# A change to a kernel

A Trainium2 kernel in raw Bass. Each change is traced through the code before it is run; then its result is given, and at the end why.

## The inputs

From the reference program:

~~~python
kernel_name = 'mk_early_fusion_d1_tok_img2048_r4_c209aa'
~~~

The reference program's inputs, by name, type and shape:

~~~text
x: float32 [8, 192, 64, 2]
txt: float32 [8, 128, 512]
L0_tok_log_dt: float32 [192]
L0_tok_B_ri: float32 [192, 64, 2]
L0_tok_inv_A_real: float32 [192, 64]
L0_tok_A_imag: float32 [192, 64]
L0_attn_Wq: float32 [512, 512]
L0_attn_Wk: float32 [512, 128]
L0_attn_Wv: float32 [512, 128]
L0_attn_Wo: float32 [512, 512]
L0_ffn_w1: float32 [2048, 512]
L0_ffn_b1: float32 [2048]
L0_ffn_w2: float32 [512, 2048]
L0_ffn_b2: float32 [512]
~~~

## The kernel

This version passes the check below. Parts that the changes do not touch are left out, as marked.

~~~python
from contextlib import ExitStack
import numpy as np
import concourse.bass as bass
from concourse import mybir
from concourse.alu_op_type import AluOpType as ALU
ACT = mybir.ActivationFunctionType
AX = mybir.AxisListType
F32 = mybir.dt.float32
BF16 = mybir.dt.bfloat16
P = 128
BATCH, TOK, TXT, D = 8, 192, 128, 512
SEQ = TOK + TXT
NS = 64
HEADS, KV, DK = 32, 8, 16
GQ = HEADS // KV
INNER = 2048
KC = D // P
# ... lines 18 to 30 left out
def spread(ap, axis, n):
    ap = ap.unsqueeze(axis)
    shape = list(ap.shape)
    shape[axis] = n
    return ap.to_broadcast(shape)
class Chain:
    def __init__(self, engine, sem, base=0):
        self.engine, self.sem, self.k, self.base = engine, sem, 0, base
# ... lines 39 to 57 left out
def state_space_tables(nc, env, x, log_dt, B_ri, inv_A, A_imag, masks_d, cols):
    colA, colA2, colB, colB2, colY1, colY2, C1, C2 = cols
    HN = 2 * NS
    with ExitStack() as ctx:
        sb = lambda n, s, d=F32: ctx.enter_context(nc.sbuf_tensor(n, s, d))
        sem = lambda n: ctx.enter_context(nc.semaphore(n))
# ... lines 64 to 85 left out
        S = lambda i: small[:, i, :]
# ... lines 87 to 113 left out
        def _(pool):
# ... lines 115 to 117 left out
            nc.gpsimd.tensor_copy(env["identb"][:, :], ident[:, :])
# ... lines 119 to 141 left out
        def _(dve):
# ... lines 143 to 261 left out
            twice = lambda ap: spread(kt(ap), 2, 2)
# ... lines 263 to 272 left out
            g_r, g_i = spread(S(GR), 1, LV), spread(S(GI), 1, LV)
# ... lines 274 to 308 left out
def state_space_rows(nc, env, cols, hrows):
# ... lines 310 to 312 left out
    with ExitStack() as ctx:
        sb = lambda n, s, d=F32: ctx.enter_context(nc.sbuf_tensor(n, s, d))
        sem = lambda n: ctx.enter_context(nc.semaphore(n))
# ... lines 316 to 323 left out
        def factors(pair, c):
            h = slice(c * HC, (c + 1) * HC)
            a, b = pair
            if a is C1 or a is C2:
                return (spread(a[:, :, h].rearrange("p k h -> p h k"), 3, LV),
                        spread(b[:, :, h].rearrange("p k h -> p h k"), 2, LV))
            return (spread(a[:, :, h].rearrange("p k h -> p h k"), 2, LV),
                    spread(b[:, :, h].rearrange("p k h -> p h k"), 3, LV))
# ... lines 332 to 403 left out
def batch_pairs(engine, body, count=BATCH):
    for slot in range(2):
        body(slot, 0, slot)
    with engine.Fori(1, count // 2) as i:
        for slot in range(2):
# ... lines 409 to 411 left out
        self.engine, self.sem, self.per = engine, sem, None
# ... lines 413 to 422 left out
def weights(nc, env, Wq, Wk, Wv, Wo, w1, b1, w2, b2, txt, hrows):
    with ExitStack() as ctx:
        sb = lambda n, s, d=F32: ctx.enter_context(nc.sbuf_tensor(n, s, d))
        sem = lambda n: ctx.enter_context(nc.semaphore(n))
# ... lines 427 to 433 left out
        identb = env["identb"]
# ... lines 435 to 453 left out
        def splits():
            for w, (src, n) in enumerate(((Wq, D), (Wk, KV * DK), (Wv, KV * DK), (Wo, D))):
# ... lines 456 to 472 left out
        def _(sp):
            for w, (src, n) in enumerate(((Wq, D), (Wk, KV * DK), (Wv, KV * DK), (Wo, D))):
# ... lines 475 to 524 left out
        def _(pe):
            for u in range(U):
# ... lines 527 to 529 left out
                for j in range(KC):
                    last = nc.tensor.transpose(psw[u % 4][:, j, :], wsign[:, u % RING, j * P:(j + 1) * P], identb[:, :])
# ... lines 532 to 535 left out
def project(nc, env, hrows, qscr, kscr):
    NT = 3
    with ExitStack() as ctx:
        sb = lambda n, s, d=F32: ctx.enter_context(nc.sbuf_tensor(n, s, d))
        sem = lambda n: ctx.enter_context(nc.semaphore(n))
# ... lines 541 to 596 left out
        def _(dve):
# ... lines 598 to 600 left out
            def body(n, i, slot):
# ... lines 602 to 620 left out
                for u in range(UN):
# ... lines 622 to 626 left out
                    E, O = psE[2 * b][0:r, 0:SEQ], psE[2 * b + 1][0:r, 0:SEQ]
# ... lines 628 to 630 left out
            batch_pairs(dve, body)
        @block.gpsimd
        def _(pool):
            pool.wait_ge(s_zc, 1)
            def body(n, i, slot):
                pool.wait_ge(s_ve, n + 1)
                nc.gpsimd.tensor_tensor(rstd[:, :], ve[:, :], half[:, :], ALU.pow).then_inc(s_rs, 1)
                for u in range(UN):
                    r = P if u < 2 else 64
                    b = (3 * slot + u) % 2
                    pool.wait_ge(s_m, 4 * (UN * n + u) + 4)
                    if not (isinstance(n, int) and n == 0 and u == 0):
                        pool.wait_ge(s_rl, UN * n + u)
                    nc.gpsimd.tensor_tensor(rot[0:r, 0, 0, :], m[0:r, b, 0, :], m[0:r, b, 1, :], ALU.subtract).then_inc(s_rot, 1)
                    nc.gpsimd.tensor_tensor(rot[0:r, 0, 1, :], m[0:r, b, 2, :], m[0:r, b, 3, :], ALU.add).then_inc(s_rot, 1)
                    pool.wait_ge(s_rh, UN * n + u + 1)
                    nc.gpsimd.tensor_tensor(parts[0:r, u % 2, 1], rot[0:r, 0], parts[0:r, u % 2, 0], ALU.subtract).then_inc(s_rl, 1)
            batch_pairs(pool, body)
        @block.scalar
        def _(act):
            def body(n, i, slot):
                for k in range(KC):
                    act.wait_ge(s_t, KC * n + k + 1)
                    if k == 0 and (not isinstance(n, int) or n >= 2):
                        act.wait_ge(s_qk, UN * (n - 1))
                        act.wait_ge(s_v, n - 1)
                    nc.scalar.copy(zh[:, slot, k, :], psT[k % 2][:, 0:SEQ]).then_inc(s_zh, 1)
                for u in range(UN):
                    r = P if u < 2 else 64
                    act.wait_ge(s_rot, 2 * (UN * n + u) + 2)
                    ps = u % 2
                    if not isinstance(n, int) or n >= 1 or u == 2:
                        act.wait_ge(s_st[ps], (128 * n if u == 0 else 64 * n if u == 1 else 128 * n + 64))
                    nc.scalar.copy(parts[0:r, ps, 0], rot[0:r, 0]).then_inc(s_rh, 1)
                act.wait_ge(s_v, n + 1)
                nc.scalar.copy(V[:, n], psV[:, 0:3 * P].rearrange("p (t g d) -> p t g d", t=3, g=KV)).then_inc(s_vout, 1)
            batch_pairs(act, body)
        @block.tensor
        def _(pe):
            def body(n, i, slot):
                pe.wait_ge(s_z, n + 1)
                for k in range(KC):
                    if not (isinstance(n, int) and n == 0 and k < 2):
                        pe.wait_ge(s_zl, KC * n + k - 1)
                    for t in range(NT):
                        r = P if t < 2 else 64
                        last = nc.tensor.transpose(psT[k % 2][:, t * P:t * P + r], Z[0:r, t, k * P:(k + 1) * P], ident[0:r, 0:r])
                    last.then_inc(s_t, 1)
                pe.wait_ge(s_zh, KC * n + KC)
                pe.wait_ge(s_zl, KC * n + KC)
                H, L = zh[:, slot], zl[:, slot]
                for u in range(UN):
                    r = P if u < 2 else 64
                    b = (3 * slot + u) % 2
                    if not (isinstance(n, int) and n == 0 and u < 2):
                        pe.wait_ge(s_m, 4 * (UN * n + u) - 4)
                    for eo in range(2):
                        w = (lambda t, k: t[:, k, u, eo, :]) if u < 2 else (lambda t, k: t[:, k, 0, eo, :])
                        wh, wl = (env["wqh"], env["wql"]) if u < 2 else (env["wkh"], env["wkl"])
                        for k in range(KC):
                            o = psE[2 * b + eo][0:r, 0:SEQ]
                            nc.tensor.matmul(o, w(wh, k), H[:, k, :], start=(k == 0), stop=False)
                            nc.tensor.matmul(o, w(wh, k), L[:, k, :], start=False, stop=False)
                            last = nc.tensor.matmul(o, w(wl, k), H[:, k, :], start=False, stop=(k == KC - 1))
                    last.then_inc(s_qk, 1)
                if not isinstance(n, int) or n >= 1:
                    pe.wait_ge(s_vout, n)
                for t, (r, p0) in enumerate(((P, 0), (P, 0), (64, 0), (64, 64))):
                    c = min(t, 2)
                    tok = slice(c * P, c * P + r)
                    o = psV[p0:p0 + r, c * P:c * P + P]
                    for k in range(KC):
                        nc.tensor.matmul(o, H[:, k, tok], env["wvh"][:, k, :], start=(k == 0), stop=False)
                        nc.tensor.matmul(o, H[:, k, tok], env["wvl"][:, k, :], start=False, stop=False)
                        last = nc.tensor.matmul(o, L[:, k, tok], env["wvh"][:, k, :], start=False, stop=(k == KC - 1))
                last.then_inc(s_v, 1)
            batch_pairs(pe, body)
def attention(nc, env, hrows, qscr, kscr, mscr, h1):
    NT = 3
    EXTRAS = (0, 0, 0, 0, 0, 2, 1, 2)
# ... lines 711 to 719 stand in the diff
        mx2 = sb("mx2", [P, HEADS // 2])
        mh = sb("mh", [P, 2, 2, HEADS], BF16)
        mh2 = sb("mh2", [P, 2, HEADS // 2], BF16)
        mT, mT2 = sb("mT", [2 * HEADS, 2 * P], BF16), sb("mT2", [HEADS, P], BF16)
        prob = sb("prob", [P, 2, GQ, 512])
        prob2 = sb("prob2", [P, 2, 8, 64])
        O = sb("O", [P, KV, NT * P])
        rinv = sb("rinv", [P, 2, NT, 16])
        keep = sb("keep", [P, 2])
        att = sb("att", [P, NT, D])
        ah, al = sb("ah", [P, KC, SEQ], BF16), sb("al", [P, KC, SEQ], BF16)
        psM = [ctx.enter_context(nc.psum_tensor(f"psM{i}", [P, 512], F32)) for i in range(2)]
        psS = [ctx.enter_context(nc.psum_tensor(f"psS{i}", [P, 2, 512], F32)) for i in range(2)]
        psP = ctx.enter_context(nc.psum_tensor("psP", [P, 8, 64], F32))
        psO = ctx.enter_context(nc.psum_tensor("psO", [P, 512], F32))
        V, ident, identb, hide, hide2, hideT, hideT2 = (env[n] for n in ("V", "ident", "identb", "hide", "hide2", "hideT", "hideT2"))
        s_zero, s_clear, s_ozero = [sem(f"s_stack_cleared{i}") for i in range(2)], sem("s_v_cleared"), sem("s_o_cleared")
        s_x = [sem(f"s_x2_{i}") for i in range(2)]
        s_wo, s_res = sem("s_wo"), sem("s_residual")
        s_in = [sem(f"s_in{i}") for i in range(2)]
        s_mrow = [sem(f"s_mrow{i}") for i in range(2)]
        s_mst, s_mt = sem("s_m_stored"), sem("s_m_turned")
        s_use, s_free = sem("s_small_bank_full"), sem("s_small_bank_free")
        s_kk, s_exp, s_k2, s_e2 = sem("s_scores"), sem("s_exp"), sem("s_scores2"), sem("s_exp2")
        s_pv, s_o = sem("s_pv"), sem("s_o_out")
        s_split, s_norm, s_ah, s_vn = sem("s_split_steps"), sem("s_norm_steps"), sem("s_ah"), sem("s_vn")
        s_hst = [sem(f"s_h1_stored{i}") for i in range(2)]
        block = ctx.enter_context(nc.Block())
        LOADS = 6
        def first(n, k=1):
            return isinstance(n, int) and n < k
        def over_batches(engine, body):
            for n in range(2):
                body(n, 0, n)
            with engine.Fori(1, BATCH // 2 - 1) as i:
                for slot in range(2):
                    body(2 * i + slot, i, slot)
            for n in range(BATCH - 2, BATCH):
                body(n, n // 2, n % 2)
        last = lambda n: isinstance(n, int) and n == BATCH - 1
        PRE, PER = 5 * KV + 1, 5 * KV + 1 + sum(EXTRAS) + 5
        def uses(n, j):
            return j if first(n, 0) else PRE + PER * n + j
        def maxima_at(n, g):
            return 5 * g if first(n, 0) else (0 if last(n) else 5 * g) + sum(EXTRAS[:g])
        def extras_at(n, g):
            return maxima_at(n, g) + (0 if last(n) else 5)
        def turn_at(n):
            return maxima_at(n, KV)
        def tail_at(n):
            return maxima_at(n, KV) + (0 if last(n) else 1)
        def output_use(n, half, t):
            return tail_at(n) + t if half else (extras_at(n, 5) + t if t < 2 else extras_at(n, 6))
        def back_use(n, k):
            return extras_at(n, 7) + k if k < 2 else tail_at(n) + NT + k - 2
        @block.sync
        def _(sp):
# ... lines 777 to 783 stand in the diff
                kv = kscr[n].rearrange("h r e p t -> (r e p) h t")
                for dst, src in ((q[0:32], qv), (q[32:48], qv[0:16]), (km[0:16], kv[0:16]), (km[16:48], kv),
                                 (ke[0:16], kv[0:16]), (ke[16:48], kv)):
                    sp.dma_start(dst, src).then_inc(s_in[slot], 16)
            def load_rows(n, i, slot):
                if not first(n, 2):
                    sp.wait_ge(s_hst[slot], 32 * i)
                sp.dma_start(X[:, slot, 0:2, :], hrows[n, 0:2 * P, :].rearrange("(t p) d -> p t d", p=P)).then_inc(s_x[slot], 16)
                sp.dma_start(X[0:64, slot, 2, :], hrows[n, 2 * P:SEQ, :]).then_inc(s_x[slot], 16)
            def rows(n, i, slot):
                sp.wait_ge(s_free, uses(n - 1, turn_at(n - 1) + 1))
                sp.dma_start(mscr[n].rearrange("r h t -> (r h) t")[:, 0:2 * P], mT[:, :]).then_inc(s_mst, 16)
                sp.dma_start(mscr[n].rearrange("r (g e) t -> (r g) e t", e=2)[:, :, 2 * P:SEQ],
                             mT2[:, :].rearrange("p (e t) -> p e t", e=2)).then_inc(s_mst, 16)
                sp.wait_ge(s_mst, 32 * n + 32)
                sp.dma_start(qs[slot][48:50], mscr[n]).then_inc(s_mrow[slot], 16)
            def store(n, i, slot):
                sp.wait_ge(s_res, NT * n + NT)
                sp.dma_start(h1[n, 0:2 * P, :].rearrange("(t p) d -> p t d", p=P), X[:, slot, 0:2, :]).then_inc(s_hst[slot], 16)
                sp.dma_start(h1[n, 2 * P:SEQ, :], X[0:64, slot, 2, :]).then_inc(s_hst[slot], 16)
            def around(n, i, slot):
                load(n + 2, i + 1, slot)
                rows(n + 1, i + slot, 1 - slot)
                store(n, i, slot)
                load_rows(n + 2, i + 1, slot)
            for slot in range(2):
                load(slot, 0, slot)
                load_rows(slot, 0, slot)
            rows(0, 0, 0)
            for slot in range(2):
                around(slot, 0, slot)
            with sp.Fori(1, BATCH // 2 - 1) as i:
                for slot in range(2):
                    around(2 * i + slot, i, slot)
            rows(BATCH - 1, BATCH // 2 - 1, 1)
            for slot in range(2):
                store(BATCH - 2 + slot, BATCH // 2 - 1, slot)
            for slot in range(2):
                sp.wait_ge(s_hst[slot], 32 * BATCH // 2)
# ... lines 823 to 829 stand in the diff
            nc.gpsimd.memset(Vn[:, :, 0:2, :, DK:2 * DK], 1.0).then_inc(s_clear, 1)
            nc.gpsimd.memset(Vn[:, :, 2:4, :, :], 0.0).then_inc(s_clear, 1)
            pool.wait_ge(s_clear, 3)
            nc.gpsimd.memset(Vn[0:64, :, 2, :, DK:2 * DK], 1.0).then_inc(s_clear, 1)
            nc.gpsimd.memset(Vn[64:P, :, 3, :, DK:2 * DK], 1.0).then_inc(s_clear, 1)
            nc.gpsimd.memset(keep[0:64, 0:1], 1.0).then_inc(s_clear, 1)
            nc.gpsimd.memset(keep[64:P, 1:2], 1.0).then_inc(s_clear, 1)
            pool.wait_ge(s_clear, 7)
        @block.tensor
        def _(pe):
            def bank(n, j, slot):
                if not (isinstance(n, int) and uses(n, j) < 2):
# ... lines 842 to 848 stand in the diff
                        nc.tensor.matmul(o[:, h * P:h * P + P], q[:, GQ * g + h, 0:P], k[:, g, 0:P], start=(h == 0), stop=False, skip_group_check=True)
                    nc.tensor.matmul(o[:, :].rearrange("p (h k) -> p h k", h=GQ), identb[:, :], spread(hide, 1, GQ), start=False, stop=True, skip_group_check=True).then_inc(s_use, 1)
                    return
                head = GQ * g + 2 * ((unit - 1) % 2)
                if unit < 3:
                    for h in range(2):
                        nc.tensor.matmul(o[:, h * 2 * P:(h + 1) * 2 * P], q[:, head + h, P:2 * P], k[:, g, 0:2 * P],
                                         start=(h == 0), stop=False, skip_group_check=True)
# ... lines 857 to 866 stand in the diff
                nc.tensor.transpose(o[0:HEADS, 2 * P:3 * P], mh2[:, :, :].rearrange("p r h -> p (r h)"), identb[:, :])
                for t in range(2):
                    last_mm = nc.tensor.transpose(o[0:2 * HEADS, t * P:(t + 1) * P], mh[:, t].rearrange("p r h -> p (r h)"), identb[:, :])
                last_mm.then_inc(s_use, 1)
            def turn_outputs(n, half, t, slot):
                pe.wait_ge(s_o, KV * n + 4 * half + 4)
                o = bank(n, output_use(n, half, t), slot)
                for c in range(4):
                    last_mm = nc.tensor.transpose(o[:, c * P:(c + 1) * P], O[:, 4 * half + c, t * P:(t + 1) * P], ident[:, :])
                last_mm.then_inc(s_use, 1)
            def turn_back(n, k, slot):
                pe.wait_ge(s_free, uses(n, output_use(n, k // 2, NT - 1)) + 1)
                o = bank(n, back_use(n, k), slot)
                for t in range(NT):
                    r = P if t < 2 else 64
                    last_mm = nc.tensor.transpose(o[:, t * P:t * P + r], att[0:r, t, k * P:(k + 1) * P], ident[0:r, 0:r])
                last_mm.then_inc(s_use, 1)
            def output_product(n, half):
                pe.wait_ge(s_free, uses(n, back_use(n, 2 * half + 1)) + 1)
                if half == 0:
                    pe.wait_ge(s_exp, 2 * KV * (n + 1))
                for t in range(NT):
                    r = P if t < 2 else 64
                    tok = slice(t * P, t * P + r)
                    o = psS[t // 2][0:r, t % 2, :]
                    for k in (2 * half, 2 * half + 1):
                        nc.tensor.matmul(o, ah[:, k, tok], env["woh"][:, k, :], start=(k == 0), stop=False)
                        nc.tensor.matmul(o, ah[:, k, tok], env["wol"][:, k, :], start=False, stop=False)
                        last_mm = nc.tensor.matmul(o, al[:, k, tok], env["woh"][:, k, :], start=False, stop=(k == KC - 1))
# ... lines 896 to 902 stand in the diff
                if g == 0 and not first(n):
                    pe.wait_ge(s_res, NT * n)
                for h in range(2):
                    o = psS[pair][:, h, :]
                    head = GQ * g + 2 * pair + h
                    nc.tensor.matmul(o[:, 0:SEQ], k[:, g, 0:P], q[:, head, :], start=True, stop=False, skip_group_check=True)
                    nc.tensor.matmul(o[:, SEQ:512], k[:, g, P:2 * P], q[:, head, P:SEQ], start=False, stop=False, skip_group_check=True)
                    for c in (0, SEQ):
# ... lines 911 to 925 stand in the diff
                    if not (first(n) and g == 0):
                        pe.wait_ge(s_o, KV * n + g)
                    pe.wait_ge(s_e2, 2 * n + g // 4 + 1)
                pe.wait_ge(s_exp, 2 * (KV * n + g) + pair + 1)
                for h in (2 * pair, 2 * pair + 1):
                    o = psO[32 * h:32 * h + 32, :]
                    p = prob[:, g % 2, h, :]
                    nc.tensor.matmul(o[:, 0:SEQ], Vn[:, n_slot, 0, g, :], p[:, 0:SEQ], start=True, stop=False, skip_group_check=True)
                    nc.tensor.matmul(o[:, P:SEQ], Vn[:, n_slot, 1, g, :], p[:, SEQ:512], start=False, stop=False, skip_group_check=True)
                    last_mm = nc.tensor.matmul(o[:, 2 * P:SEQ], Vn[:, n_slot, 2 + h % 2, g, :], prob2[:, g // 4, 2 * (g % 4) + h // 2, :],
                                               start=False, stop=True, skip_group_check=True)
                if pair:
                    last_mm.then_inc(s_pv, 1)
            def body(n, i, slot):
                pe.wait_ge(s_mrow[slot], 16 * i + 16)
                pe.wait_ge(s_vn, n + 1)
                if not last(n):
                    pe.wait_ge(s_in[1 - slot], 16 * LOADS * (i + 1 + slot))
                def maxima(g, *units):
                    if not last(n):
                        for unit in units:
                            maximum(n, g, unit, slot)
                for g in range(KV):
                    if g % 4 == 0:
                        scores2(n, g // 4, slot)
# ... lines 951 to 961 stand in the diff
                        turn_outputs(n, 0, 0, slot)
                        turn_outputs(n, 0, 1, slot)
                    if g == 6:
                        turn_outputs(n, 0, 2, slot)
                    if g == 7:
                        turn_back(n, 0, slot)
                        turn_back(n, 1, slot)
                for pair in range(2):
                    values(n, KV - 1, pair, slot)
                if not last(n):
                    turn_maxima(n, slot)
                for t in range(NT):
                    turn_outputs(n, 1, t, slot)
                output_product(n, 0)
                for k in (2, 3):
                    turn_back(n, k, slot)
                output_product(n, 1)
            pe.wait_ge(s_in[0], 16 * LOADS)
            for g in range(KV):
                for unit in range(5):
                    maximum(-1, g, unit, 1)
            turn_maxima(-1, 1)
            over_batches(pe, body)
        @block.scalar
        def _(act):
            def exps(n, g):
                for pair in range(2):
                    act.wait_ge(s_kk, 2 * (KV * n + g) + pair + 1)
                    if pair == 0 and not (first(n) and g < 2):
                        act.wait_ge(s_pv, KV * n + g - 1)
                    nc.scalar.activation(prob[:, g % 2, 2 * pair:2 * pair + 2, :], psS[pair][:, :, :], ACT.Exp, scale=DK ** -0.5).then_inc(s_exp, 1)
            def out(n, g):
                act.wait_ge(s_pv, KV * n + g + 1)
                nc.scalar.copy(O[:, g, 0:SEQ], psO[:, 0:SEQ]).then_inc(s_o, 1)
            def parts(n, k, slot):
                act.wait_ge(s_use, uses(n, back_use(n, k)) + 1)
                nc.scalar.copy(ah[:, k, :], psM[(1 + slot + back_use(n, k)) % 2][:, 0:SEQ]).then_inc(s_ah, 1)
            def body(n, i, slot):
                for g in range(KV):
                    if g % 4 == 0:
                        act.wait_ge(s_k2, 2 * n + g // 4 + 1)
                        if not first(n):
                            act.wait_ge(s_pv, KV * (n - 1) + g + 4)
                        nc.scalar.activation(prob2[:, g // 4], psP[:, :, :], ACT.Exp, scale=DK ** -0.5).then_inc(s_e2, 1)
                    exps(n, g)
                    if g:
                        out(n, g - 1)
                for k in range(2):
                    parts(n, k, slot)
                out(n, KV - 1)
                for k in (2, 3):
                    parts(n, k, slot)
            over_batches(act, body)
        @block.vector
        def _(dve):
            split, norm = Steps(dve, s_split), Steps(dve, s_norm)
            def bank(n, j, slot):
                dve.wait_ge(s_use, uses(n, j) + 1)
                return psM[(1 + slot + j) % 2]
            def maximum(n, g, unit, slot=1):
                o = bank(n, maxima_at(n, g) + unit, slot)
                h = GQ * g + 2 * ((unit - 1) % 2)
                if unit == 0:
                    to, of = mx[:, 0, GQ * g:GQ * g + GQ], o[:, :].rearrange("p (h k) -> p h k", h=GQ)
                elif unit < 3:
                    to, of = mx[:, 1, h:h + 2], o[:, :].rearrange("p (h k) -> p h k", h=2)
                else:
                    to, of = mx2[:, h // 2:h // 2 + 1], o[:, 0:SEQ]
                nc.vector.tensor_reduce(to, of, AX.X, ALU.max, negate=True).then_inc(s_free, 1)
            def split_maxima(n, slot=1):
                b = turn_at(n)
                split.begin(n + 1)
                dve.wait_ge(s_free, uses(n, b))
                split.link(nc.vector.tensor_copy(mh[:, :, 0, :], mx[:, :, :]))
                split.link(nc.vector.tensor_copy(mh2[:, 0, :], mx2[:, :]))
                split.wait()
                nc.vector.tensor_tensor(mh[:, :, 1, :], mx[:, :, :], mh[:, :, 0, :], ALU.subtract)
                nc.vector.tensor_tensor(mh2[:, 1, :], mx2[:, :], mh2[:, 0, :], ALU.subtract).then_inc(s_mt, 1)
                split.end()
                o = bank(n, b, slot)[:, :].bitcast(BF16)
                if not (isinstance(n, int) and n < 0):
                    dve.wait_ge(s_mst, 32 * (n + 1))
                nc.vector.tensor_copy(mT[:, :], o[0:2 * HEADS, 0:2 * P])
                nc.vector.tensor_copy(mT2[:, :], o[0:HEADS, 2 * P:3 * P]).then_inc(s_free, 1)
            def place_values(n, slot):
                if not first(n, 2):
                    dve.wait_ge(s_pv, KV * (n - 1))
                nc.vector.tensor_scalar(Vn[:, slot, 0:2, :, 0:DK], V[:, n, 0:2], 1.0, None, ALU.mult)
                for side in range(2):
                    v = nc.vector.tensor_scalar(Vn[:, slot, 2 + side, :, 0:DK], V[:, n, 2], keep[:, side:side + 1], None, ALU.mult)
                v.then_inc(s_vn, 1)
            def normalise(n, half, t, slot):
                r = P if t < 2 else 64
                o = bank(n, output_use(n, half, t), slot)[0:r, :].rearrange("p (h c) -> p h c", c=2 * DK)
                norm.link(nc.vector.reciprocal(rinv[0:r, half, t, :], o[:, :, DK]))
                norm.wait()
                nc.vector.tensor_tensor(att[0:r, t, 256 * half:256 * half + 256].rearrange("p (h d) -> p h d", d=DK),
                                        o[:, :, 0:DK], spread(rinv[0:r, half, t, :], 2, DK), ALU.mult).then_inc(s_free, 1)
            def low_part(n, k, slot):
                o = bank(n, back_use(n, k), slot)
                dve.wait_ge(s_ah, KC * n + k + 1)
                nc.vector.tensor_tensor(al[:, k, :], o[:, 0:SEQ], ah[:, k, :], ALU.subtract).then_inc(s_free, 1)
            def body(n, i, slot):
                norm.begin(n)
                for g in range(KV):
                    if not last(n):
                        for unit in range(5):
                            maximum(n, g, unit, slot)
                    if g == 5:
                        normalise(n, 0, 0, slot)
                        normalise(n, 0, 1, slot)
                    if g == 6:
                        normalise(n, 0, 2, slot)
                    if g == 7:
                        low_part(n, 0, slot)
                        low_part(n, 1, slot)
                if not last(n):
                    split_maxima(n, slot)
                    place_values(n + 1, 1 - slot)
                for t in range(NT):
                    normalise(n, 1, t, slot)
                norm.end()
                for k in (2, 3):
                    low_part(n, k, slot)
                dve.wait_ge(s_x[slot], 32 * i + 32)
                for t in range(NT):
# ... lines 1088 to 1096 stand in the diff
            split_maxima(-1)
            dve.wait_ge(s_clear, 7)
            place_values(0, 0)
            over_batches(dve, body)
def feed_forward(nc, env, h1, out):
    TILES = BATCH * SEQ // P
    Q4 = INNER // 512
    with ExitStack() as ctx:
        sb = lambda n, s, d=F32: ctx.enter_context(nc.sbuf_tensor(n, s, d))
        sem = lambda n: ctx.enter_context(nc.semaphore(n))
        H = sb("H", [P, 2, D])
        z, hb = sb("z3", [P, D]), sb("hb", [P, 2, D])
        gate = sb("gate3", [P, 1])
        stats, mv = sb("stats3", [P, 6]), sb("mv3", [P, 2])
        sc1, sc2 = sb("sc1", [P, 16]), sb("sc2", [P, 2, 16])
        sg1, sg2 = sb("sg1", [P, 2]), sb("sg2", [P, 2])
        az, ag, ss = sb("az", [P, 1]), sb("ag", [P, 2]), sb("ss", [P, 2])
        xq, gq = sb("xq", [P, 2, KC, P], BF16), sb("gq", [P, 2, IC, P], BF16)
        g = sb("g", [P, 2, INNER])
        junk = sb("junk", [P, INNER], BF16)
        y = sb("y", [P, 2, D])
        NUMBERS = (-0.5, -1.0, 1e-5, 1e-6, 1.0 / INNER, D ** -0.5, INNER ** -0.5)
        expo = sb("expo", [P, len(NUMBERS)])
        ROOT, INVERT, EPS_LN, EPS_RMS, PER_INNER, BY_D, BY_INNER = (expo[:, j:j + 1] for j in range(len(NUMBERS)))
        psX = ctx.enter_context(nc.psum_tensor("psX", [P, KC, P], F32))
        psH = [ctx.enter_context(nc.psum_tensor(f"psH{i}", [P, 512], F32)) for i in range(4)]
        psG = [ctx.enter_context(nc.psum_tensor(f"psG{i}", [P, KC, P], F32)) for i in range(2)]
        psY = ctx.enter_context(nc.psum_tensor("psY", [P, 512], F32))
        ident = env["ident"]
        s_h = [sem(f"s_h_in{i}") for i in range(2)]
        s_yst = [sem(f"s_y_stored{i}") for i in range(2)]
        s_c = sem("s_ffn_consts")
        s_d, s_p, s_p1, s_p2 = (sem(n) for n in ("s_ffn_dve_steps", "s_ffn_norm_steps", "s_ffn_scale1_steps", "s_ffn_scale2_steps"))
        (s_ve, s_rstd, s_az, s_sc1, s_q1, s_xt, s_xq, s_f1, s_pre, s_gelu, s_sq, s_ag, s_sc2, s_q2, s_gt, s_gq, s_f2, s_y, s_hb) = (
            sem(n) for n in ("s_ve3", "s_rstd3", "s_az", "s_scale1", "s_q1", "s_xt", "s_xq", "s_f1", "s_pre", "s_gelu", "s_sq", "s_ag",
                             "s_scale2", "s_q2", "s_gt", "s_gq", "s_f2", "s_y", "s_hb"))
        rows_in, rows_out = (t.rearrange("b s d -> (b s) d").rearrange("(n p) d -> n p d", p=P) for t in (h1, out))
        block = ctx.enter_context(nc.Block())
        first = lambda n, k=1: isinstance(n, int) and n < k
        def over_rounds(engine, body):
            def peeled(n):
                body(n, n // 2, n % 2, tuple(0 <= n + d < TILES for d in (2, 1, 0, -1)))
            for n in range(-2, 3):
                peeled(n)
            with engine.Fori(1, TILES // 2 - 2) as i:
                body(2 * i + 1, i, 1, (True,) * 4)
                body(2 * i + 2, i + 1, 0, (True,) * 4)
            for n in range(TILES - 3, TILES + 1):
                peeled(n)
        @block.sync
        def _(sp):
            def load(n, i, slot):
                if not first(n, 2):
                    sp.wait_ge(s_hb, n - 1)
                sp.dma_start(H[:, slot, :], rows_in[n]).then_inc(s_h[slot], 16)
            def body(n, i, slot, tiles):
                if tiles[3]:
                    sp.wait_ge(s_y, n)
                    sp.dma_start(rows_out[n - 1], y[:, 1 - slot, :]).then_inc(s_yst[1 - slot], 16)
                if tiles[0] and not (isinstance(n, int) and n == TILES - 3):
                    load(n + 3, i + 1 + slot, 1 - slot)
            load(0, 0, 0)
            over_rounds(sp, body)
            for slot in range(2):
                sp.wait_ge(s_yst[slot], 16 * TILES // 2)
        @block.vector
        def _(dve):
            ch = Steps(dve, s_d)
            for j, value in enumerate(NUMBERS):
                c = nc.vector.memset(expo[:, j:j + 1], value)
            c.then_inc(s_c, 1)
            def statistics(n, i, slot):
                ch.begin(n)
                dve.wait_ge(s_h[slot], 16 * i + 16)
                ch.link(nc.vector.bn_stats(stats[:, :], H[:, slot, :]))
                ch.wait()
                if not first(n):
                    dve.wait_ge(s_sc1, n)
                nc.vector.memset(gate[:, :], 0.0)
                nc.vector.bn_aggr(mv[:, :], stats[:, :]).then_inc(s_ve, 1)
# ... lines 1177 to 1343 left out
def build(nc, x, txt, log_dt, B_ri, inv_A, A_imag, Wq, Wk, Wv, Wo, w1, b1, w2, b2, rope, masks, out):
    hrows = nc.dram_tensor("hrows", (BATCH, SEQ, D), F32).ap()
    qscr = nc.dram_tensor("qscr", (BATCH, HEADS, 2, 2, DK // 2, SEQ), BF16).ap()
    kscr = nc.dram_tensor("kscr", (BATCH, KV, 2, 2, DK // 2, SEQ), BF16).ap()
    mscr = nc.dram_tensor("mscr", (BATCH, 2, HEADS, SEQ), BF16).ap()
    h1 = nc.dram_tensor("h1", (BATCH, SEQ, D), F32).ap()
    with ExitStack() as ctx:
        sb = lambda n, s, d=F32: ctx.enter_context(nc.sbuf_tensor(n, s, d))
        env = {"ident": sb("ident", [P, P]), "identb": sb("identb", [P, P], BF16)}
        env["masks"], maskb = sb("masks", [P, 3 * P]), sb("maskb", [P, 3 * P], BF16)
        env["maskb"] = maskb
        env["hide"], env["hide2"], env["hideT"], env["hideT2"] = maskb[:, 0:P], maskb[:, P:P + 64], maskb[:, P + 64:2 * P + 64], maskb[:, 2 * P + 64:3 * P]
# ... lines 1356 to 1364 left out
        for n in ("wvh", "wvl"):
            env[n] = sb(n, [P, KC, KV * DK], BF16)
# ... lines 1367 to 1374 left out
        with ExitStack() as c2:
            env["V"] = c2.enter_context(nc.sbuf_tensor("V", [P, BATCH, 3, KV, DK], F32))
# ... lines 1377 to 1400 left out
~~~

## The check

Each version is built for the chip and then run in the instruction-level simulator with its race detector on. The run must end, and the outputs must be finite and agree with the reference within bounds. A version can fail by a data race, a semaphore race, a deadlock, NaN or inf, wrong values, a read of memory that it has not written, or a refusal by the build. The simulator fills memory that was never written with NaN and refuses most reads of bytes that still belong to an earlier tile. The race detector takes semaphore waits and drains, with what follows from them, as order. Queue order serves between TensorE's matmuls and transposes, except in the row-tile case below; on another engine it does not order a compute instruction's write after an earlier compute instruction's read, whatever the distance. It also counts as data races, when nothing orders them, two engines on one PSUM bank and 32-partition quadrant, reads included; two matmuls from different row tiles of one tiling mode into one bank and quadrant; and two Pool instructions in which different Q7 cores both read or both write the same 16 partitions, the cores being counted from each operand's start partition. A wait on an engine's compute instruction covers its earlier compute instructions. Most reads of SBUF or PSUM bytes last written under another tensor's name are refused, padding included.

## Change 1, to the kernel above

~~~diff
--- before.py
+++ after.py
@@ -711,9 +711,9 @@
     with ExitStack() as ctx:
         sb = lambda n, s, d=F32: ctx.enter_context(nc.sbuf_tensor(n, s, d))
         sem = lambda n: ctx.enter_context(nc.semaphore(n))
-        qs = [sb(f"qs{i}", [P, HEADS, SEQ], BF16) for i in range(2)]
-        kmax = [sb(f"kmax{i}", [P, KV, SEQ], BF16) for i in range(2)]
-        kexp = [sb(f"kexp{i}", [P, KV, SEQ], BF16) for i in range(2)]
+        qs = [sb(f"qs{i}", [64, HEADS, SEQ], BF16) for i in range(2)]
+        kmax = [sb(f"kmax{i}", [64, KV, SEQ], BF16) for i in range(2)]
+        kexp = [sb(f"kexp{i}", [64, KV, SEQ], BF16) for i in range(2)]
         Vn = sb("Vn", [P, 2, 4, KV, 2 * DK])
         X = sb("X2", [P, 2, NT, D])
         mx = sb("mx", [P, 2, HEADS])
@@ -777,7 +777,7 @@
             def load(n, i, slot):
                 q, km, ke = qs[slot], kmax[slot], kexp[slot]
                 if first(n, 2):
-                    sp.wait_ge(s_zero[slot], 3)
+                    sp.wait_ge(s_zero[slot], 1)
                 else:
                     sp.wait_ge(s_kk, 2 * KV * (n - 1))
                 qv = qscr[n].rearrange("h r e p t -> (r e p) h t")
@@ -823,7 +823,8 @@
         @block.gpsimd
         def _(pool):
             for i in range(2):
-                nc.gpsimd.memset(kexp[i][:, :, :], 1.0).then_inc(s_zero[i], 1)
+                nc.gpsimd.memset(kexp[i][32:64, :, :], 1.0).then_inc(s_zero[i], 1)
+            pool.wait_ge(s_zero[1], 1)
             nc.gpsimd.memset(O[:, :, SEQ:NT * P], 0.0).then_inc(s_ozero, 1)
             nc.gpsimd.memset(keep[:, :], 0.0).then_inc(s_clear, 1)
             pool.wait_ge(s_ozero, 1)
@@ -842,7 +843,7 @@
                     pe.wait_ge(s_free, uses(n, j) - 1)
                 return psM[(1 + slot + j) % 2]
             def maximum(n, g, unit, slot):
-                q, k = qs[1 - slot], kmax[1 - slot]
+                q, k = qs[1 - slot][0:48], kmax[1 - slot][0:48]
                 o = bank(n, maxima_at(n, g) + unit, slot)
                 if unit == 0:
                     for h in range(GQ):
@@ -857,10 +858,11 @@
                     nc.tensor.matmul(o[:, :].rearrange("p (h k) -> p h k", h=2)[:, :, P:2 * P], identb[:, :],
                                      spread(hide, 1, 2), start=False, stop=True, skip_group_check=True).then_inc(s_use, 1)
                 else:
+                    nc.tensor.matmul(o[:, 2 * P:SEQ], identb[:, :], hide2, start=True, stop=False, skip_group_check=True)
                     for h in range(2):
-                        nc.tensor.matmul(o[64 * h:64 * h + 64, 0:SEQ], q[:, head + h, 2 * P:SEQ], k[:, g, :],
-                                         start=True, stop=False, skip_group_check=True)
-                    nc.tensor.matmul(o[:, 2 * P:SEQ], identb[:, :], hide2, start=False, stop=True, skip_group_check=True).then_inc(s_use, 1)
+                        last_mm = nc.tensor.matmul(o[64 * h:64 * h + 64, 0:SEQ], q[:, head + h, 2 * P:SEQ], k[:, g, :],
+                                                   start=False, stop=(h == 1), skip_group_check=True)
+                    last_mm.then_inc(s_use, 1)
             def turn_maxima(n, slot):
                 pe.wait_ge(s_mt, n + 2)
                 o = bank(n, turn_at(n), slot)[:, :].bitcast(BF16)
@@ -896,7 +898,7 @@
                     if half:
                         last_mm.then_inc(s_wo, 1)
             def scores(n, g, pair, slot):
-                q, k = qs[slot], kexp[slot]
+                q, k = qs[slot][0:50], kexp[slot][0:50]
                 u = 2 * (KV * n + g) + pair
                 if not (first(n) and g == 0):
                     pe.wait_ge(s_exp, u - 1)
@@ -911,15 +913,15 @@
                         last_mm = nc.tensor.matmul(o[:, c:c + P], identb[:, :], hideT, start=False, stop=(c > 0), skip_group_check=True)
                 last_mm.then_inc(s_kk, 1)
             def scores2(n, half, slot):
-                q, k = qs[slot], kexp[slot]
+                q, k = qs[slot][0:50], kexp[slot][0:50]
                 if not (first(n) and half == 0):
                     pe.wait_ge(s_e2, 2 * n + half)
+                nc.tensor.matmul(psP[:, :, :], identb[:, :], spread(hideT2, 1, 8), start=True, stop=False, skip_group_check=True)
                 for j in range(8):
                     for h in range(2):
                         head = 16 * half + 2 * j + h
-                        nc.tensor.matmul(psP[64 * h:64 * h + 64, j, :], k[:, head // GQ, 2 * P:SEQ], q[:, head, 2 * P:SEQ],
-                                         start=(j == 0), stop=False, skip_group_check=True)
-                last_mm = nc.tensor.matmul(psP[:, :, :], identb[:, :], spread(hideT2, 1, 8), start=False, stop=True, skip_group_check=True)
+                        last_mm = nc.tensor.matmul(psP[64 * h:64 * h + 64, j, :], k[:, head // GQ, 2 * P:SEQ], q[:, head, 2 * P:SEQ],
+                                                   start=False, stop=(j == 7), skip_group_check=True)
                 last_mm.then_inc(s_k2, 1)
             def values(n, g, pair, n_slot):
                 if pair == 0:
@@ -951,11 +953,9 @@
                     scores(n, g, 0, slot)
                     maxima(g, 0)
                     scores(n, g, 1, slot)
-                    maxima(g, 1)
+                    maxima(g, 1, 2)
                     if g:
                         values(n, g - 1, 0, slot)
-                    maxima(g, 2)
-                    if g:
                         values(n, g - 1, 1, slot)
                     maxima(g, 3, 4)
                     if g == 5:
@@ -1088,9 +1088,6 @@
                     r = P if t < 2 else 64
                     dve.wait_ge(s_wo, NT * n + t + 1)
                     nc.vector.tensor_tensor(X[0:r, slot, t, :], psS[t // 2][0:r, t % 2, :], X[0:r, slot, t, :], ALU.add).then_inc(s_res, 1)
-            for i in range(2):
-                nc.vector.memset(qs[i][:, :, :].bitcast(F32), 0.0).then_inc(s_zero[i], 1)
-                nc.vector.memset(kmax[i][:, :, :].bitcast(F32), 0.0).then_inc(s_zero[i], 1)
             for g in range(KV):
                 for unit in range(5):
                     maximum(-1, g, unit)
~~~

### Trace

1. The hunks, in order.
   - Allocation: `qs`, `kmax` and `kexp` go from `[P, ...]` to `[64, ...]`.
   - `load`: the wait on `s_zero[slot]` goes from 3 to 1.
   - Pool: the memset covers only `kexp[i][32:64]`, followed by a new `pool.wait_ge(s_zero[1], 1)`.
   - `maximum`: q and k are cut to rows 0:48. In units 3 and 4 the mask matmul moves first with `start=True`, and `s_use` moves to the h=1 product.
   - `scores`, `scores2`: operands are cut to rows 0:50. In `scores2` the mask goes first, and `s_k2` moves to the last product.
   - PE body: maxima unit 2 moves ahead of `values(n, g - 1, 0, slot)`.
   - DVE: four memsets with `s_zero` increments go away.

2. Allocation and contents. No tensor grows, so space is no issue. Could a contracted row be unwritten? `q[0:32]`, `q[32:48]` and `qs[slot][48:50]` are DMA destinations, so rows 0..49 of `qs` get bytes. `km[0:16]` and `km[16:48]` fill `kmax` rows 0..47, and `maximum` takes exactly 0:48. `ke[0:16]` and `ke[16:48]` fill `kexp` rows 0..47. Rows 48 and 49 come from the memset of 32:64 and stay 1.0, since no DMA touches them. Rows 50..63 of `qs` and 48..63 of `kmax` are unwritten, but no matmul slice reaches them. All DMA destinations lie below row 50.

3. Do the values stay the same? Formerly, rows 50..127 of `qs` were zero, so they added 0 to scores. Rows 48..127 of `kmax` were zero, so the maxima ignored rows 48 and 49 of `qs`. Cutting to 50 and 48 drops only zero terms. The maxima rows still meet ones in `kexp[48:50]`.

4. `s_zero`. The only increments left are Pool's, one per slot. SP waits for 1 before the first loads of each slot; later loads use `s_kk`. No wait for 3 is left among the printed lines, so the count is met. The DMA to `ke[16:48]` overlaps memset rows 32..47, and it is issued after the wait. PE's read of rows 48..49 follows by memset, `s_zero`, SP, load, `s_in[slot]`, PE. The batch-0 maxima wait for `s_in[0]` 16*6 = 96: six loads at 16 each. Batch 1 waits for `s_in[1]` at 96*(0+1+0) = 96 in body 0. Batch 2 (slot 0) waits, in body 1, for 96*(0+1+1) = 192. Consistent.

5. Do the `q` and `km` loads now run onto bytes an earlier phase still uses? They wait only for Pool's memset, no longer for DVE's. The printed `load_rows(slot, 0, slot)` writes the new `X2` with no wait of its own for n < 2, only behind `load`'s wait for Pool's memset, so entry to this block has to be ordered by the end of the previous `Block`. The end of the previous block itself is not printed. The new loads rely on no more than `X2` does.

6. Pool cores. The memset starts at partition 32, so cores counted from there put core 0 on 32..47 and core 1 on 48..63. The next memset, of `O[:, :, SEQ:NT * P]`, starts at 0 and puts cores 2 and 3 there. The Trainium skill's GPSIMD page says consecutive Pool instructions are no barrier between cores, so this pair would be a race if unordered. The inserted wait on `s_zero[1]` stands between them. It waits for the second memset and so covers the first. The two `kexp` memsets have equal start and equal cores. Later, `Vn[64:P]` follows `pool.wait_ge(s_clear, 3)`, where keep, ones and zeros make exactly 3. Closed by the added line.

7. `maximum`, unit 3, bank o. `bank()` runs before the new mask matmul, so its `s_free` wait still guards the first write.
   - The mask matmul writes columns 256..319 on all 128 partitions with `start=True`. By the PSUM page of the Trainium skill this clears the bank's bits on all four quadrants and sets those 64 columns.
   - h=0 writes partitions 0..63, columns 0..319, without start: 0..255 overwrite, 256..319 add to the mask.
   - h=1 does the same on 64..127.
   - Nothing afterwards clears bits. DVE reads `o[:, 0:SEQ]`, fully written on all partitions, after `s_use`.
   One increment per unit remains, so `uses` still matches.

8. `scores2`. The mask fills 8*64 = 512 columns with `start=True`, after the `s_e2` wait that frees `psP`. Each of the 16 products then adds into its own 64-partition, 64-column block: j = 0..7, h = 0 and 1 cover the bank once. Formerly products came first, mask last; for visible entries the sum is product plus a mask term in either order, in fp32. `s_k2` sits on the last product, j=7, h=1, and covers earlier ones. One increment per half remains.

9. Row tiles. Contractions of 48 and 50 rows start at partition 0, which places them in row tile 0 of a 64-row mode; the identity products use all 128 rows. Is that a forbidden pair in one bank? The rule names different row tiles of one tiling mode. Every short product is in row tile 0, and the full-height product belongs to another mode. For order on overlapping bytes, the 64-row tile shares row groups with the full array, and the skill's TensorE page has matmuls start and end in program order. The untouched `project` transposes with r = P and then r = 64 into one `psT` bank show both heights meeting in a bank, though on disjoint columns; that supports the bank rule only. Outputs at partition 64 with M = 64 are column tiles, allowed in one bank on disjoint partitions. The skill does not require the contraction to be a multiple of 32.

10. PE reorder: is there a cycle? Take n=0, g=1. PE now does scores 0, max 0, scores 1, max 1, max 2, values(0, 0), values(0, 1), max 3 and 4. Max 2 needs the bank of max 0 freed, which DVE does on `s_use` alone; DVE's sequence for g is maxima 0..4 with nothing from `values` between them. At g=6 DVE first finishes normalise(0,0) and (0,1), whose transposes PE issued at the end of g=5. ACT's `exps(n, 1)` needs only `s_kk` here, and its `out(n, 0)` needs `s_pv` of `values(0, ...)`, which now comes only slightly later. A middle trip, n=3, g=4: ACT waits on `s_pv` at 8*2+8 = 24, from batch 2, already issued. In the last batch no maxima are emitted, so `values` follow one another as before. No edge runs back.

11. Removed DVE memsets. Nothing else waited on them; DVE now begins with `maximum(-1, 0, 0)`, which waits for `s_use` 1. PE gives that after `s_in[0]`, which hangs only on SP and Pool. No new startup cycle.

12. Buffer reuse. Load n+2 waits for `s_kk` 16*(n+1), all `scores` of batch n. `scores2(n, 1)` is issued at g=4, before the last of them, and batch n's maxima ran in body n-1. The moved maxima in body n read the other slot, whose next load needs all of body n+1's scores. Safe.

13. Weighing: the riskiest new access is the Pool memset starting at partition 32 next to full-height memsets, closed by `pool.wait_ge(s_zero[1], 1)`. Second is the mix of 50-row and 128-row products in one accumulation, closed by all short products using row tile 0. No fault was found; the forecast is that the version passes, with a small reserve for the detector's treatment of mixed heights.

Verdict before the run: it passes the check (chance of passing: 88 in 100).

### Result

The version passed the check.

## Why change 1 passed

A near version failed with a data race:

~~~text
RaceCondition: Serialization hazard (Pool instruction with Q7 core 0 writing SBUF partitions 32-47 then Pool instruction with Q7 core 2 writing SBUF partitions 32-47): the earlier instruction is Pool instruction #149 and engine Pool is only synchronized with Pool instructions through #147 when the current instruction issues; two Q7 cores both reading, or both writing, the same 16 SBUF partitions at the same time can corrupt data and hang the Pool engine (seen on trn2 hardware). Make the Pool engine wait for the earlier instruction's completion before it issues the current one.
Earlier instruction:
[cut]
~~~

From that version to this one (the hunks that bear on the fault; 2 others are left out):

~~~diff
--- before.py
+++ after.py
@@ -825,4 +825,5 @@
             for i in range(2):
                 nc.gpsimd.memset(kexp[i][32:64, :, :], 1.0).then_inc(s_zero[i], 1)
+            pool.wait_ge(s_zero[1], 1)
             nc.gpsimd.memset(O[:, :, SEQ:NT * P], 0.0).then_inc(s_ozero, 1)
             nc.gpsimd.memset(keep[:, :], 0.0).then_inc(s_clear, 1)
~~~

The easiest break was in the Pool block. `nc.gpsimd.memset(kexp[i][32:64, :, :], 1.0)` starts at partition 32, so core 0 writes 32-47 and core 1 writes 48-63. The next memsets, of `O[:, :, SEQ:NT * P]` and `keep[:, :]`, start at 0, so core 2 writes 32-47. Two cores then write the same 16 partitions. The check's text and the message state the rule, and the message requires Pool to wait for the earlier instruction's completion.

The near version lacked `pool.wait_ge(s_zero[1], 1)`. It failed with core 0, then core 2, writing 32-47, the earlier being Pool #149 with Pool synchronized only through #147. The pair is likely a `kexp` memset and the `O` memset; the message names neither tensor. In this version the wait on the second `kexp` memset covers the first as well, and it stands before `O`. In the kernel before the change, `kexp[i][:, :, :]` started at 0, so the core maps agreed and no wait was needed.

The near version also differed in two hunks that are not printed. Its message concerns only Pool, and the added wait answers it, so those hunks are not what cleared this race. The new order of the mask products is sound by the code: the `start=True` mask product goes first, and later products only overwrite or add.

The trace in hindsight. No step's conclusion is false, but step 10 has one wrong remark: `s_pv` does not come later. Only pair 1 of `values` increments it, and unit 2 already stood before `values(n, g - 1, 1, slot)`, so the same PE instructions precede it as before. Step 6 decided the outcome: it derived cores 0 and 1 against 2 and 3 from the start partitions and closed the pair with the added wait; the near version's message confirms core 0 against core 2 on 32-47. The pass settles, for the checker only, step 9's doubt about 48- and 50-row products sharing a bank with 128-row ones, and step 10's question about a cycle after unit 2 moved ahead of `values`. Step 5 rested on the unprinted end of the previous block, as it said. Step 9's placement in a 64-row mode was an inference; the pass does not prove it for the chip.

To carry over. To carry over, when a Pool memset is narrowed to start at another partition, recount which Q7 core writes each 16 partitions against its Pool neighbours, and check that a wait on its completion or an explicit drain separates any pair in which different cores write the same 16 partitions.
